# A change to a kernel

A Trainium2 kernel in raw Bass. Each change is traced through the code before it is run; then its result is given, and at the end why.

## The inputs

From the reference program:

~~~python
kernel_name = 'mk_adj_resnorm_d1_adj_r2_12a254'
_drawn_inputs = setup_inputs
def setup_inputs(seed: int=0):
    np.random.seed(seed)
    _w = jnp.asarray
    def _rec_inputs():
        import jax
        import jax.numpy as jnp
        _gk = jax.random.key(seed)
        x = 7.22e-05 + 1 * jax.random.normal(jax.random.fold_in(_gk, 1), (4096, 512), jnp.float32)
        _a = jax.random.bernoulli(jax.random.fold_in(_gk, 2), 0.00195312, (4096, 4096))
        _a = jnp.logical_or(_a, jnp.swapaxes(_a, -1, -2))
        _a = jnp.logical_or(_a, jnp.eye(4096, dtype=bool))
        _af = _a.astype(jnp.float32)
        adj = _af
        return (x, adj)
    x, adj = _rec_inputs()
    def _L0_gnn_setup():
        import jax, jax.numpy as jnp
        import numpy as np
        N = 4096
        D = 512
        key = jax.random.key(seed)
        ks = jax.random.split(key, 13)
        w_scale = 1.0 / np.sqrt(D)
        inp = {'query': jax.random.normal(ks[0], (N, D), dtype=jnp.float32), 'key': jax.random.normal(ks[1], (N, D), dtype=jnp.float32), 'value': jax.random.normal(ks[2], (N, D), dtype=jnp.float32), 'adj_matrix': jax.random.randint(ks[3], (N, N), 0, 2).astype(jnp.float32), 'Wq': jax.random.normal(ks[4], (D, D), dtype=jnp.float32) * w_scale, 'bq': jax.random.normal(ks[5], (D,), dtype=jnp.float32) * 0.01, 'Wk': jax.random.normal(ks[6], (D, D), dtype=jnp.float32) * w_scale, 'bk': jax.random.normal(ks[7], (D,), dtype=jnp.float32) * 0.01, 'Wv': jax.random.normal(ks[8], (D, D), dtype=jnp.float32) * w_scale, 'bv': jax.random.normal(ks[9], (D,), dtype=jnp.float32) * 0.01, 'Wm': jax.random.normal(ks[10], (D, D), dtype=jnp.float32) * w_scale, 'bm': jax.random.normal(ks[11], (D,), dtype=jnp.float32) * 0.01}
        return inp
    _L0_gnn_all = _L0_gnn_setup()
    _L0_gnn_in = {k: v for k, v in _L0_gnn_all.items() if k in ('key', 'value', 'Wq', 'bq', 'Wk', 'bk', 'Wv', 'bv', 'Wm', 'bm')}
    del _L0_gnn_all
    return {'x': x, 'adj': adj, 'L0_gnn_key': _L0_gnn_in['key'], 'L0_gnn_value': _L0_gnn_in['value'], 'L0_gnn_Wq': _L0_gnn_in['Wq'], 'L0_gnn_bq': _L0_gnn_in['bq'], 'L0_gnn_Wk': _L0_gnn_in['Wk'], 'L0_gnn_bk': _L0_gnn_in['bk'], 'L0_gnn_Wv': _L0_gnn_in['Wv'], 'L0_gnn_bv': _L0_gnn_in['bv'], 'L0_gnn_Wm': _L0_gnn_in['Wm'], 'L0_gnn_bm': _L0_gnn_in['bm']}
def setup_inputs(seed=0):
    import zlib
    import numpy as np
    out = dict(_drawn_inputs(seed))
    spreads = {}
    factors = {'L0_gnn_bq': 64.0, 'L0_gnn_bk': 64.0, 'L0_gnn_bv': 6.107, 'L0_gnn_bm': 5.687}
    for name, (base, spread) in spreads.items():
        noise = np.random.default_rng([zlib.crc32(name.encode()), seed]).standard_normal(out[name].shape)
        drawn = base * np.exp(spread * noise) if base else spread * noise
        out[name] = jnp.asarray(drawn.astype(out[name].dtype))
    for name, factor in factors.items():
        out[name] = (out[name] * factor).astype(out[name].dtype)
    return out
~~~

## The kernel

This version passes the check below. Parts that the changes do not touch are left out, as marked.

~~~python
from contextlib import ExitStack
import concourse.bass as bass
from concourse import mybir
ALU = mybir.AluOpType
ACT = mybir.ActivationFunctionType
AX = mybir.AxisListType
F32 = mybir.dt.float32
F32R = mybir.dt.float32r
BF16 = mybir.dt.bfloat16
I32 = mybir.dt.int32
P = 128
N = 4096
D = 512
C = D // P
W = 512
G = W // P
NB = N // W
SCALE = 1.0 / float(N) ** 0.5
CUT = 1e-5
MASKED = -1e9
EPS = 1e-5
LN_OPS = 5 + 3 * 3
def gnn_attention_kernel(nc, x, adj, xT, keyT, valT, Wq, Wk, Wv, WmT, bq, bk, bv, bm, ident_in,
                         q_scratch, out):
    adj_t = adj.rearrange("(b g p) (j m) -> b j g p m", g=G, p=P, m=W)
    x_t = x.rearrange("(b g p) d -> b p g d", g=G, p=P)
    out_t = out.rearrange("(b g p) d -> b p g d", g=G, p=P)
    with ExitStack() as ctx:
        def sb(name, shape, dt=F32, where=ctx):
            return where.enter_context(nc.sbuf_tensor(name, [P] + shape, dt))
        def sem(name):
            return ctx.enter_context(nc.semaphore(name))
        acc = ctx.enter_context(nc.psum_tensor("acc", [P, G, W], F32))
        ps_s = ctx.enter_context(nc.psum_tensor("ps_s", [P, 2, W], F32))
        ps_t = ctx.enter_context(nc.psum_tensor("ps_t", [P, 2, W], F32))
        ident = sb("ident", [P])
# ... lines 37 to 39 left out
        rbias = sb("rbias", [1])
        r_new = sb("r_new", [G])
        r_all = sb("r_all", [NB * G])
        mx, mx_tile, neg_mx = sb("mx", [G]), sb("mx_tile", [G]), sb("neg_mx", [G])
        esum, rowsum, rinv = sb("esum", [G]), sb("rowsum", [G]), sb("rinv", [G])
        ysum, ysq = sb("ysum", [G]), sb("ysq", [G])
        neg_mean, shift = sb("neg_mean", [G]), sb("shift", [G])
# ... lines 47 to 50 left out
        q_hl = sb("q_hl", [C, 2, W], F32R)
        adj_s = sb("adj_s", [G, W])
# ... lines 53 to 60 left out
            w1 = sb("w1", [D], F32, early)
            m_h, m_l = (sb(n, [C, D], F32R, early) for n in ("m_h", "m_l"))
            q_out = sb("q_out", [C, 2, W], F32R, early)
            wq_s, wk_s, wv_s, wm_s = (sb(n, [C, D], F32, early) for n in ("wq_s", "wk_s", "wv_s", "wm_s"))
# ... lines 65 to 68 left out
        t_s = sb("t_s", [G, NB, W])
# ... lines 70 to 73 left out
            lo.append(sb("lo1", [C, W], F32R, stream))
        prob = sb("prob", [G, W])
        p_h, p_l = sb("p_h", [2, W], F32R), sb("p_l", [2, W], F32R)
        v_h, v_l = sb("v_h", [2, D], F32R), sb("v_l", [2, D], F32R)
        wqk_in, wvm_in = sem("wqk_in"), sem("wvm_in")
        raw_in = [sem("raw_in0"), sem("raw_in1")]
        y_in = sem("y_in")
        q_in = sem("q_in")
        adj_in = [sem(f"adj_in{g}") for g in range(G)]
        q_stored = [sem(f"q_stored{c}") for c in range(C)]
        out_stored = sem("out_stored")
        reps = sem("reps")
        wmm = sem("wmm")
        w_hi = sem("w_hi")
        hi_done, lo_done = sem("hi_done"), sem("lo_done")
        group = sem("group")
        acc_free = sem("acc_free")
        q_hi = sem("q_hi")
        bias_moved = sem("bias_moved")
        r_part, r_done = sem("r_part"), sem("r_done")
# ... lines 94 to 98 left out
        sum_done = sem("sum_done")
        turned = sem("turned")
        ph_done, pl_done = sem("ph_done"), sem("pl_done")
        vh_done, vl_done = sem("vh_done"), sem("vl_done")
        pv_done = sem("pv_done")
        rinv_done = sem("rinv_done")
        acc_read = sem("acc_read")
        ln_op = sem("ln_op")
        sq_done = sem("sq_done")
        kh_done = sem("kh_done")
        ln_done = sem("ln_done")
        KEY0 = 2 * NB
        block = ctx.enter_context(nc.Block())
        @block.sync
        def _(sp):
            for dst, src in ((wq_s, Wq), (wk_s, Wk)):
                sp.dma_start(dst[:], src.rearrange("(c p) d -> p c d", p=P)).then_inc(wqk_in, 16)
            for dst, src in ((bq_c, bq), (bk_c, bk)):
                sp.dma_start(dst[:], src).then_inc(wqk_in, 16)
            sp.dma_start(raw[0][:], xT[0]).then_inc(raw_in[0], 16)
            for dst, src in ((wv_s, Wv), (wm_s, WmT)):
                sp.dma_start(dst[:], src.rearrange("(c p) d -> p c d", p=P)).then_inc(wvm_in, 16)
# ... lines 121 to 124 left out
            def load_raw(k, tile, number):
                sp.wait_ge(lo_done, number - 1)
                sp.dma_start(raw[k][:], tile).then_inc(raw_in[k], 16)
            def store_q(b):
                for c in range(C):
                    sp.wait_ge(acc_free, 2 * C + 4 * b + c + 1)
                    sp.dma_start(q_scratch[b, :, c], q_out[:, c].bitcast(F32)).then_inc(q_stored[c], 16)
# ... lines 132 to 138 left out
                    store_q(2 * pair + k)
            load_raw(0, valT[0], NB)
            x_rows(NB - 2)
            store_q(NB - 2)
            load_raw(1, keyT[0], NB + 1)
            store_q(NB - 1)
            for c in range(C):
                sp.wait_ge(q_stored[c], 16 * NB)
            sp.dma_start(q_hl[:].bitcast(F32), q_scratch[0]).then_inc(q_in, 16)
            for g in range(G):
                sp.dma_start(adj_s[:, g], adj_t[0, 0, g]).then_inc(adj_in[g], 16)
            def load_adj(b, j, t, groups=range(G)):
                for g in groups:
                    sp.wait_ge(t_done, 4 * t + g - 3)
                    sp.dma_start(adj_s[:, g], adj_t[b, j, g]).then_inc(adj_in[g], 16)
            def load_key(j, t):
                sp.wait_ge(lo_done, KEY0 + t)
                sp.dma_start(raw[0][:], keyT[j]).then_inc(raw_in[0], 16)
            with sp.Fori(1, NB) as j:
                load_raw(0, valT[j], 2 * j + NB)
                load_raw(1, keyT[j], 2 * j + NB + 1)
                load_adj(0, j, j)
            load_raw(0, keyT[0], KEY0 + NB)
            sp.wait_ge(acc_free, 2 * C + 8 * NB)
            sp.dma_start(y[:], x_t[0]).then_inc(y_in, 16)
            def open_block(b):
                load_adj(b, 0, NB * b, range(3))
                sp.wait_ge(group, 4 * KEY0 + 4 * NB * b)
                sp.dma_start(q_hl[:].bitcast(F32), q_scratch[b]).then_inc(q_in, 16)
                load_adj(b, 0, NB * b, range(3, G))
                load_key(1, NB * b + 1)
                load_adj(b, 1, NB * b + 1)
            def turn_y(b):
                sp.wait_ge(ln_done, 4 * b + 4)
                sp.dma_start(out_t[b], y[:]).then_inc(out_stored, 16)
                sp.wait_ge(out_stored, 16 * b + 16)
            def rest(b):
                with sp.Fori(2, NB) as j:
                    t = sp.snap(NB * b + j)
                    load_key(j, t)
                    load_adj(b, j, t)
            open_block(1)
            rest(1)
            with sp.Fori(2, NB) as b:
                load_key(0, NB * b)
                open_block(b)
                turn_y(b - 2)
                sp.dma_start(y[:], x_t[b - 1]).then_inc(y_in, 16)
                rest(b)
# ... lines 188 to 191 left out
        def _(pe):
            def times(out, a, b, start, stop, last=True):
                n = len(a)
                for i, ((ah, al), (bh, bl)) in enumerate(zip(a, b)):
                    pe.matmul(out, ah, bh, start=start and i == 0, stop=False, skip_group_check=True)
                    pe.matmul(out, ah, bl, start=False, stop=False, skip_group_check=True)
                    mm = pe.matmul(out, al, bh, start=False, stop=stop and i == n - 1, skip_group_check=True)
                return mm
            pe.wait_ge(wqk_in, 64)
            for c in range(C):
                for o in range(C):
                    mm = pe.matmul(acc[:, c], wq_s[:, o, c * P:(c + 1) * P], wk_s[:, o], start=o == 0, stop=o == C - 1)
                mm.then_inc(wmm, 1)
            pe.wait_ge(wvm_in, 80)
            for c in range(C):
                bank = (ps_s if c < 2 else ps_t)[:, c % 2]
# ... lines 208 to 236 left out
            with pe.Fori(0, NB // 2) as pair:
                for k in range(2):
                    project_x(k, 2 * pair + k)
            def project_value(k, j):
                pe.wait_ge(lo_done, NB + 2 * j + 1)
                for e in range(G):
                    pe.wait_ge(acc_free, 4 * NB + 4 * j + e + 5)
                    cols = slice(e * P, (e + 1) * P)
# ... lines 245 to 250 left out
                rows = slice(g * P, (g + 1) * P)
                times(ps_s[:, g % 2], [(q_hl[:, c, 0, rows], q_hl[:, c, 1, rows]) for c in range(C)],
                      [(hi[k][:, c], lo[k][:, c]) for c in range(C)], True, True).then_inc(group, 1)
            def turn(u, c):
                if c == 0:
                    pe.wait_ge(exp_done, 4 * u + 4)
                for g in range(G):
                    mm = pe.transpose(ps_t[:, c % 2, g * P:(g + 1) * P], prob[:, g, c * P:(c + 1) * P], ident[:])
                mm.then_inc(turned, 1)
            def product(u, c, first):
                pe.wait_ge(pl_done, 4 * u + c + 1)
                pe.wait_ge(vl_done, 4 * u + c + 1)
                for g in range(G):
                    rows = slice(g * P, (g + 1) * P)
                    mm = times(acc[:, g], [(p_h[:, c % 2, rows], p_l[:, c % 2, rows])],
                               [(v_h[:, c % 2], v_l[:, c % 2])], first and c == 0, False)
                mm.then_inc(pv_done, 1)
            def step(u, first=False, results=None):
                for g in range(3):
                    scores(0, u + NB, g, KEY0 + NB + u)
                turn(u, 0)
# ... lines 272 to 276 left out
                    product(u, c, first)
                    if c < 2:
                        turn(u, c + 2)
            def last_step(u, first=False, more=True):
                if first:
                    pe.wait_ge(sq_done, 4 * (NB - 1))
                for c in range(4):
                    product(u, c, first)
                    if c < 2:
                        turn(u, c + 2)
                    elif more:
                        turn(u + 1, c - 2)
            with pe.Fori(0, NB) as j:
                project_value(0, j)
                for g in range(G):
                    if g == 0:
                        pe.wait_ge(q_in, 16)
                    scores(1, j, g, NB + 1 + 2 * j)
            pe.wait_ge(q_in, 32)
            step(0, first=True)
            with pe.Fori(0, NB - 2) as b:
                with pe.Fori(1, NB) as j:
                    step(pe.snap(NB * b + j))
                pe.wait_ge(q_in, 16 * b + 48)
                step(pe.snap(NB * b + NB), first=True, results=4 * b + 4)
            with pe.Fori(1, NB) as j:
                step(pe.snap(NB * (NB - 2) + j))
            last = NB * (NB - 1)
            turn(last, 0)
            turn(last, 1)
            last_step(last, first=True)
            with pe.Fori(1, NB - 1) as j:
                last_step(pe.snap(last + j))
            last_step(last + NB - 1, more=False)
        @block.scalar
        def _(act):
            def split_hi(k, number, loads, groups, pieces=range(1)):
                act.wait_ge(raw_in[k], 16 * loads)
                if groups is not None:
                    act.wait_ge(group, groups)
                act.activation(hi[k][:], raw[k][:], ACT.Copy).then_inc(hi_done, 1)
# ... lines 318 to 340 left out
            def magnitude(t, g):
                act.wait_ge(s_read, 4 * t + g + 3)
                act.activation(mag[:, g % 2], adj_s[:, g], ACT.Abs).then_inc(mag_done, 1)
            def exps(u, b, j):
                act.wait_ge(mx_done, b + 1)
                act.wait_ge(turned, 4 * u)
                act.wait_ge(sum_done, u)
                for g in range(G):
                    act.activation(prob[:, g], t_s[:, g, j], ACT.Exp, bias=neg_mx[:, g:g + 1],
                                   accum_out=esum[:, g:g + 1]).then_inc(exp_done, 1)
            def v_part(u, j, c):
                if not (isinstance(u, int) and u == 0 and c < 2):
                    act.wait_ge(pv_done, 4 * u + c - 1)
                act.activation(v_h[:, c % 2], v_s[:, 4 * j + c], ACT.Copy).then_inc(vh_done, 1)
            def p_part(u, c):
                act.wait_ge(turned, 4 * u + c + 1)
                act.activation(p_h[:, c % 2], ps_t[:, c % 2], ACT.Copy).then_inc(ph_done, 1)
            def key_part(u, c):
                if c == 0:
                    act.wait_ge(raw_in[0], 16 * (6 + NB + u))
                    act.wait_ge(group, 4 * KEY0 + 4 * NB + 4 + 4 * u)
                act.activation(hi[0][:, c], raw[0][:, c], ACT.Copy).then_inc(kh_done, 1)
            def squares(b, g):
                if g == 0:
                    act.wait_ge(ln_op, LN_OPS * b + 1)
                act.activation(acc[:, g], y[:, g], ACT.Square, bias=neg_mean[:, g:g + 1],
                               accum_out=ysq[:, g:g + 1]).then_inc(sq_done, 1)
            def normalised(b):
                act.wait_ge(ln_op, LN_OPS * b + LN_OPS)
                for g in range(G):
                    act.activation(y[:, g], y[:, g], ACT.Identity, bias=shift[:, g:g + 1],
                                   scale=rs[:, g:g + 1]).then_inc(ln_done, 1)
            def step(u, b, j, finish=None, with_scores=True, ahead=True):
                if with_scores:
                    v_part(u, j, 0)
                    v_part(u, j, 1)
                exps(u, b, j)
                if finish is not None:
                    squares(finish, 0)
                    squares(finish, 1)
                if with_scores:
                    magnitude(u + NB, 0)
                if finish is not None:
                    squares(finish, 2)
                    squares(finish, 3)
                if with_scores:
                    magnitude(u + NB, 1)
                    p_part(u, 0)
                    magnitude(u + NB, 2)
                    p_part(u, 1)
                    magnitude(u + NB, 3)
                else:
                    for c in range(2):
                        v_part(u, j, c)
                        p_part(u, c)
                if ahead:
                    key_part(u, 0)
                    key_part(u, 1)
                v_part(u, j, 2)
                p_part(u, 2)
                if ahead:
                    key_part(u, 2)
                    key_part(u, 3)
                v_part(u, j, 3)
                p_part(u, 3)
                if finish is not None:
                    normalised(finish)
            with act.Fori(0, NB) as j:
                split_hi(1, None, j + NB // 2 + 1, 8 * j + 4 * NB)
                split_hi(0, None, j + NB // 2 + 2, 8 * j + 4 * NB + 4)
                for g in range(G):
                    magnitude(j, g)
            step(0, 0, 0)
            with act.Fori(0, NB - 2) as b:
                with act.Fori(1, NB) as j:
                    step(act.snap(NB * b + j), b, j)
                step(act.snap(NB * b + NB), b + 1, 0, finish=b)
            with act.Fori(1, NB - 1) as j:
                step(act.snap(NB * (NB - 2) + j), NB - 2, j)
            step(NB * (NB - 1) - 1, NB - 2, NB - 1, ahead=False)
            step(NB * (NB - 1), NB - 1, 0, finish=NB - 2, with_scores=False, ahead=False)
            with act.Fori(1, NB) as j:
                step(act.snap(NB * (NB - 1) + j), NB - 1, j, with_scores=False, ahead=False)
            for g in range(G):
                squares(NB - 1, g)
            normalised(NB - 1)
        @block.vector
        def _(dve):
            def minus_hi(lo_part, whole, hi_part):
                return dve.tensor_tensor(lo_part, whole, hi_part.bitcast(F32), ALU.subtract)
            def split_lo(k, number):
                dve.wait_ge(hi_done, number + 1)
                minus_hi(lo[k][:], raw[k][:], hi[k][:]).then_inc(lo_done, 1)
            dve.memset(ones[:], 1.0).then_inc(reps, 1)
            dve.wait_ge(wqk_in, 64)
            dve.wait_ge(wvm_in, 80)
            dve.wait_ge(reps, 1)
            for o in range(C):
# ... lines 439 to 460 left out
            with dve.Fori(0, NB // 2) as pair:
                for k in range(2):
                    b = 2 * pair + k
                    split_lo(1 - k, b + 1)
                    dve.wait_ge(y_in, 16 * b + 16)
                    for g in range(G):
                        dve.tensor_tensor_reduce(y[:, g], y[:, g], w1[:], 1.0, 0.0, ALU.mult, ALU.add,
                                                 r_new[:, g:g + 1]).then_inc(r_part, 1)
                    dve.wait_ge(r_part, 4 * b + 4)
                    dve.tensor_scalar(r_all[:, bass.ds(4 * b, G)], r_new[:], rbias[:, 0:1], None,
                                      ALU.add).then_inc(r_done, 1)
                    for c in range(C):
                        dve.wait_ge(q_hi, 4 * b + c + 1)
                        dve.scalar_tensor_tensor(q_out[:, c, 1], acc[:, c], qbias[:, c:c + 1],
                                                 q_out[:, c, 0].bitcast(F32), ALU.add,
                                                 ALU.subtract).then_inc(acc_free, 1)
            dve.wait_ge(r_done, NB)
            dve.tensor_copy(vbias[:], vbias_early[:]).then_inc(bias_moved, 1)
            dve.wait_ge(bias_moved, 1)
            def v_tile(j, last=False):
                for c in range(G):
                    dve.wait_ge(group, 4 * NB + 8 * j + (G if last else c + 1))
                    dve.tensor_tensor(v_s[:, bass.ds(4 * j + c, 1)], acc[:, c], vbias[:], ALU.add).then_inc(acc_free, 1)
            def weighted(b, t, g, groups):
                dve.wait_ge(group, groups)
                dve.wait_ge(adj_in[g], 16 * t + 16)
                dve.scalar_tensor_tensor(adj_s[:, g], ps_s[:, g % 2], r_all[:, bass.ds(4 * b + g, 1)],
                                         adj_s[:, g], ALU.add, ALU.mult).then_inc(s_read, 1)
# ... lines 489 to 494 left out
            def tile_maximum(j, g, first):
                dve.drain()
                dve.tensor_reduce((mx if first else mx_tile)[:, g:g + 1], t_s[:, g, j], AX.X,
                                  ALU.max).then_inc(mx_part, 2 if first and g == G - 1 else 1)
            def maximum(t, first=False):
                if not first:
                    dve.wait_ge(mx_part, 5 * t + 4)
                    dve.tensor_tensor(mx[:], mx[:], mx_tile[:], ALU.max).then_inc(mx_part, 1)
            def block_maximum(b):
                dve.wait_ge(mx_part, 5 * NB * (b + 1))
                dve.tensor_scalar(neg_mx[:], mx[:], -1.0, None, ALU.mult).then_inc(mx_done, 1)
            def v_part(u, j, c):
                dve.wait_ge(vh_done, 4 * u + c + 1)
                minus_hi(v_l[:, c % 2], v_s[:, 4 * j + c], v_h[:, c % 2]).then_inc(vl_done, 1)
            def p_part(u, c):
                dve.wait_ge(ph_done, 4 * u + c + 1)
                minus_hi(p_l[:, c % 2], ps_t[:, c % 2], p_h[:, c % 2]).then_inc(pl_done, 1)
            def key_part(u, c):
                dve.wait_ge(kh_done, 4 * u + c + 1)
                low = minus_hi(lo[0][:, c], raw[0][:, c], hi[0][:, c])
                if c == C - 1:
                    low.then_inc(lo_done, 1)
# ... lines 517 to 520 left out
                else:
                    dve.wait_ge(sum_done, u)
                    dve.tensor_tensor(rowsum[:], rowsum[:], esum[:], ALU.add).then_inc(sum_done, 1)
            def take_out(b, g):
                if g == 0:
                    dve.wait_ge(sum_done, NB * b + NB)
                    dve.reciprocal(rinv[:], rowsum[:]).then_inc(rinv_done, 1)
                    dve.wait_ge(rinv_done, b + 1)
                    dve.wait_ge(pv_done, 4 * NB * b + 4 * NB)
                    dve.wait_ge(y_in, 16 * (NB + b + 1))
# ... lines 531 to 556 left out
            def ln_steps(b, steps):
                if b is not None:
                    for n in steps:
                        ln_step(b, n)
            def step(u, b, j, first=False, finish=None, ahead=True):
                t = u + NB
                scored = 4 * KEY0 + 4 * NB + 4 * u
                if finish is not None:
                    take_out(finish, 0)
                    take_out(finish, 1)
                v_part(u, j, 0)
                if finish is None:
                    v_part(u, j, 1)
                weighted(b + 1, t, 0, scored + 1)
                if finish is not None:
                    take_out(finish, 2)
                    take_out(finish, 3)
                    ln_step(finish, 1)
                sums(u, first)
                masked(j, t, 0)
                weighted(b + 1, t, 1, scored + 2)
                if finish is not None:
                    v_part(u, j, 1)
                tile_maximum(j, 0, first)
                masked(j, t, 1)
                weighted(b + 1, t, 2, scored + 3)
                tile_maximum(j, 1, first)
                p_part(u, 0)
                masked(j, t, 2)
                weighted(b + 1, t, 3, scored + 4)
                ln_steps(finish, (2,))
                p_part(u, 1)
                ln_steps(finish, (3,))
                tile_maximum(j, 2, first)
                ln_steps(finish, (4,))
                masked(j, t, 3)
                ln_steps(finish, (5,))
                tile_maximum(j, 3, first)
                ln_steps(finish, (6,))
                v_part(u, j, 2)
                ln_steps(finish, (7,))
                p_part(u, 2)
                ln_steps(finish, (8,))
                if ahead:
                    for c in range(2):
                        key_part(u, c)
                        ln_steps(finish, (9 + c,))
                v_part(u, j, 3)
                ln_steps(finish, (11,))
                p_part(u, 3)
                ln_steps(finish, (12,))
                if ahead:
                    for c in range(2, 4):
                        key_part(u, c)
                        ln_steps(finish, (11 + c,))
                maximum(t, first)
            def last_step(u, j, first=False, finish=None):
                if finish is not None:
                    for g in range(G):
                        take_out(finish, g)
                    ln_step(finish, 1)
                sums(u, first)
                for c in range(4):
                    v_part(u, j, c)
                    p_part(u, c)
                ln_steps(finish, range(2, LN_OPS + 1))
            def first_scores(j, first=False, last=False):
                split_lo(1, NB + 2 * j + 1)
                v_tile(j, last)
                split_lo(0, NB + 2 * j + 2)
                for g in range(G):
                    weighted(0, j, g, 4 * NB + 4 + 8 * j + g + 1)
                    if g:
                        tile_maximum(j, g - 1, first)
                    masked(j, j, g)
                tile_maximum(j, G - 1, first)
                maximum(j, first)
            first_scores(0, first=True)
            with dve.Fori(1, NB - 1) as j:
                first_scores(j)
            first_scores(NB - 1, last=True)
            block_maximum(0)
            step(0, 0, 0, first=True)
            with dve.Fori(0, NB - 2) as b:
                with dve.Fori(1, NB) as j:
                    step(dve.snap(NB * b + j), b, j)
                block_maximum(b + 1)
                step(dve.snap(NB * b + NB), b + 1, 0, first=True, finish=b)
            with dve.Fori(1, NB - 1) as j:
                step(dve.snap(NB * (NB - 2) + j), NB - 2, j)
            step(NB * (NB - 1) - 1, NB - 2, NB - 1, ahead=False)
            block_maximum(NB - 1)
            last_step(NB * (NB - 1), 0, first=True, finish=NB - 2)
            with dve.Fori(1, NB) as j:
                last_step(dve.snap(NB * (NB - 1) + j), j)
            for g in range(G):
                take_out(NB - 1, g)
            ln_steps(NB - 1, range(1, LN_OPS + 1))
def kernel(x, adj, L0_gnn_key, L0_gnn_value, L0_gnn_Wq, L0_gnn_bq, L0_gnn_Wk, L0_gnn_bk,
# ... lines 656 to 674 left out
    args = [nc.dram_tensor(f"in_{n}_dram", a.shape, F32, kind="ExternalInput").ap() for n, a in arrays.items()]
    q_scratch = nc.dram_tensor("q_scratch", (NB, P, C, 2, W), F32, kind="Internal").ap()
    out = nc.dram_tensor("out_dram", (N, D), F32, kind="ExternalOutput").ap()
# ... lines 678 to 681 left out
~~~

## The check

Each version is built for the chip and then run in the instruction-level simulator with its race detector on. The run must end, and the outputs must be finite and agree with the reference within bounds. A version can fail by a data race, a semaphore race, a deadlock, NaN or inf, wrong values, a read of memory that it has not written, or a refusal by the build. The simulator fills memory that was never written with NaN and refuses most reads of bytes that still belong to an earlier tile.

## Change 1, to the kernel above

~~~diff
--- before.py
+++ after.py
@@ -75,7 +75,8 @@
         prob = sb("prob", [G, W])
         p_h, p_l = sb("p_h", [2, W], F32R), sb("p_l", [2, W], F32R)
         v_h, v_l = sb("v_h", [2, D], F32R), sb("v_l", [2, D], F32R)
-        wqk_in, wvm_in = sem("wqk_in"), sem("wvm_in")
+        wqk_in = [sem(f"wqk_in{o}") for o in range(C)]
+        wvm_in, b_in = sem("wvm_in"), sem("b_in")
         raw_in = [sem("raw_in0"), sem("raw_in1")]
         y_in = sem("y_in")
         q_in = sem("q_in")
@@ -111,10 +112,11 @@
         block = ctx.enter_context(nc.Block())
         @block.sync
         def _(sp):
-            for dst, src in ((wq_s, Wq), (wk_s, Wk)):
-                sp.dma_start(dst[:], src.rearrange("(c p) d -> p c d", p=P)).then_inc(wqk_in, 16)
+            for o in range(C):
+                for dst, src in ((wq_s, Wq), (wk_s, Wk)):
+                    sp.dma_start(dst[:, o], src[o * P:(o + 1) * P]).then_inc(wqk_in[o], 16)
             for dst, src in ((bq_c, bq), (bk_c, bk)):
-                sp.dma_start(dst[:], src).then_inc(wqk_in, 16)
+                sp.dma_start(dst[:], src).then_inc(b_in, 16)
             sp.dma_start(raw[0][:], xT[0]).then_inc(raw_in[0], 16)
             for dst, src in ((wv_s, Wv), (wm_s, WmT)):
                 sp.dma_start(dst[:], src.rearrange("(c p) d -> p c d", p=P)).then_inc(wvm_in, 16)
@@ -139,14 +141,14 @@
                     store_q(2 * pair + k)
             load_raw(0, valT[0], NB)
             x_rows(NB - 2)
+            for g in range(G):
+                sp.dma_start(adj_s[:, g], adj_t[0, 0, g]).then_inc(adj_in[g], 16)
+            for c in range(C):
+                sp.wait_ge(q_stored[c], 16)
+            sp.dma_start(q_hl[:].bitcast(F32), q_scratch[0]).then_inc(q_in, 16)
             store_q(NB - 2)
             load_raw(1, keyT[0], NB + 1)
             store_q(NB - 1)
-            for c in range(C):
-                sp.wait_ge(q_stored[c], 16 * NB)
-            sp.dma_start(q_hl[:].bitcast(F32), q_scratch[0]).then_inc(q_in, 16)
-            for g in range(G):
-                sp.dma_start(adj_s[:, g], adj_t[0, 0, g]).then_inc(adj_in[g], 16)
             def load_adj(b, j, t, groups=range(G)):
                 for g in groups:
                     sp.wait_ge(t_done, 4 * t + g - 3)
@@ -154,18 +156,22 @@
             def load_key(j, t):
                 sp.wait_ge(lo_done, KEY0 + t)
                 sp.dma_start(raw[0][:], keyT[j]).then_inc(raw_in[0], 16)
-            with sp.Fori(1, NB) as j:
+            def load_q(b):
+                sp.wait_ge(group, 4 * (KEY0 + NB * b - (1 if isinstance(b, int) else 0)))
+                sp.dma_start(q_hl[:].bitcast(F32), q_scratch[b]).then_inc(q_in, 16)
+            with sp.Fori(1, NB - 1) as j:
                 load_raw(0, valT[j], 2 * j + NB)
                 load_raw(1, keyT[j], 2 * j + NB + 1)
                 load_adj(0, j, j)
+            load_raw(0, keyT[NB - 1], KEY0 + NB - 2)
+            load_adj(0, NB - 1, NB - 1)
+            load_raw(1, valT[NB - 1], KEY0 + NB - 1)
+            for c in range(C):
+                sp.wait_ge(q_stored[c], 16 * NB)
+            load_q(1)
             load_raw(0, keyT[0], KEY0 + NB)
-            sp.wait_ge(acc_free, 2 * C + 8 * NB)
-            sp.dma_start(y[:], x_t[0]).then_inc(y_in, 16)
-            def open_block(b):
-                load_adj(b, 0, NB * b, range(3))
-                sp.wait_ge(group, 4 * KEY0 + 4 * NB * b)
-                sp.dma_start(q_hl[:].bitcast(F32), q_scratch[b]).then_inc(q_in, 16)
-                load_adj(b, 0, NB * b, range(3, G))
+            load_adj(1, 0, NB)
+            def second_tile(b):
                 load_key(1, NB * b + 1)
                 load_adj(b, 1, NB * b + 1)
             def turn_y(b):
@@ -177,11 +183,16 @@
                     t = sp.snap(NB * b + j)
                     load_key(j, t)
                     load_adj(b, j, t)
-            open_block(1)
+            second_tile(1)
+            sp.wait_ge(acc_free, 2 * C + 8 * NB)
+            sp.dma_start(y[:], x_t[0]).then_inc(y_in, 16)
             rest(1)
             with sp.Fori(2, NB) as b:
                 load_key(0, NB * b)
-                open_block(b)
+                load_adj(b, 0, NB * b, range(3))
+                load_q(b)
+                load_adj(b, 0, NB * b, range(3, G))
+                second_tile(b)
                 turn_y(b - 2)
                 sp.dma_start(y[:], x_t[b - 1]).then_inc(y_in, 16)
                 rest(b)
@@ -197,11 +208,12 @@
                     pe.matmul(out, ah, bl, start=False, stop=False, skip_group_check=True)
                     mm = pe.matmul(out, al, bh, start=False, stop=stop and i == n - 1, skip_group_check=True)
                 return mm
-            pe.wait_ge(wqk_in, 64)
-            for c in range(C):
-                for o in range(C):
+            for o in range(C):
+                pe.wait_ge(wqk_in[o], 32)
+                for c in range(C):
                     mm = pe.matmul(acc[:, c], wq_s[:, o, c * P:(c + 1) * P], wk_s[:, o], start=o == 0, stop=o == C - 1)
-                mm.then_inc(wmm, 1)
+                    if o == C - 1:
+                        mm.then_inc(wmm, 1)
             pe.wait_ge(wvm_in, 80)
             for c in range(C):
                 bank = (ps_s if c < 2 else ps_t)[:, c % 2]
@@ -237,8 +249,8 @@
             with pe.Fori(0, NB // 2) as pair:
                 for k in range(2):
                     project_x(k, 2 * pair + k)
-            def project_value(k, j):
-                pe.wait_ge(lo_done, NB + 2 * j + 1)
+            def project_value(k, j, number):
+                pe.wait_ge(lo_done, number + 1)
                 for e in range(G):
                     pe.wait_ge(acc_free, 4 * NB + 4 * j + e + 5)
                     cols = slice(e * P, (e + 1) * P)
@@ -251,21 +263,24 @@
                 rows = slice(g * P, (g + 1) * P)
                 times(ps_s[:, g % 2], [(q_hl[:, c, 0, rows], q_hl[:, c, 1, rows]) for c in range(C)],
                       [(hi[k][:, c], lo[k][:, c]) for c in range(C)], True, True).then_inc(group, 1)
-            def turn(u, c):
+            probs = (prob, adj_s)
+            def turn(u, c, source=prob):
                 if c == 0:
                     pe.wait_ge(exp_done, 4 * u + 4)
                 for g in range(G):
-                    mm = pe.transpose(ps_t[:, c % 2, g * P:(g + 1) * P], prob[:, g, c * P:(c + 1) * P], ident[:])
+                    mm = pe.transpose(ps_t[:, c % 2, g * P:(g + 1) * P], source[:, g, c * P:(c + 1) * P], ident[:])
                 mm.then_inc(turned, 1)
-            def product(u, c, first):
+            def product(u, c, first, taken=None):
                 pe.wait_ge(pl_done, 4 * u + c + 1)
                 pe.wait_ge(vl_done, 4 * u + c + 1)
                 for g in range(G):
+                    if taken is not None and c == 0:
+                        pe.wait_ge(acc_read, taken - G + g + 1)
                     rows = slice(g * P, (g + 1) * P)
                     mm = times(acc[:, g], [(p_h[:, c % 2, rows], p_l[:, c % 2, rows])],
                                [(v_h[:, c % 2], v_l[:, c % 2])], first and c == 0, False)
                 mm.then_inc(pv_done, 1)
-            def step(u, first=False, results=None):
+            def step(u, first=False, results=None, more=False):
                 for g in range(3):
                     scores(0, u + NB, g, KEY0 + NB + u)
                 turn(u, 0)
@@ -277,21 +292,24 @@
                     product(u, c, first)
                     if c < 2:
                         turn(u, c + 2)
-            def last_step(u, first=False, more=True):
-                if first:
-                    pe.wait_ge(sq_done, 4 * (NB - 1))
+                    elif more:
+                        turn(u + 1, c - 2, adj_s)
+            def last_step(u, k, first=False, more=True):
                 for c in range(4):
-                    product(u, c, first)
+                    product(u, c, first, taken=4 * (NB - 1) if first else None)
                     if c < 2:
-                        turn(u, c + 2)
+                        turn(u, c + 2, probs[k])
                     elif more:
-                        turn(u + 1, c - 2)
-            with pe.Fori(0, NB) as j:
-                project_value(0, j)
+                        turn(u + 1, c - 2, probs[1 - k])
+            with pe.Fori(0, NB - 1) as j:
+                project_value(0, j, NB + 2 * j)
                 for g in range(G):
                     if g == 0:
                         pe.wait_ge(q_in, 16)
                     scores(1, j, g, NB + 1 + 2 * j)
+            for g in range(G):
+                scores(0, NB - 1, g, KEY0 + NB - 2)
+            project_value(1, NB - 1, KEY0 + NB - 1)
             pe.wait_ge(q_in, 32)
             step(0, first=True)
             with pe.Fori(0, NB - 2) as b:
@@ -299,15 +317,17 @@
                     step(pe.snap(NB * b + j))
                 pe.wait_ge(q_in, 16 * b + 48)
                 step(pe.snap(NB * b + NB), first=True, results=4 * b + 4)
-            with pe.Fori(1, NB) as j:
+            with pe.Fori(1, NB - 1) as j:
                 step(pe.snap(NB * (NB - 2) + j))
             last = NB * (NB - 1)
-            turn(last, 0)
-            turn(last, 1)
-            last_step(last, first=True)
-            with pe.Fori(1, NB - 1) as j:
-                last_step(pe.snap(last + j))
-            last_step(last + NB - 1, more=False)
+            step(last - 1, more=True)
+            last_step(last, 1, first=True)
+            last_step(last + 1, 0)
+            with pe.Fori(1, NB // 2 - 1) as pair:
+                last_step(pe.snap(last + 2 * pair), 1)
+                last_step(pe.snap(last + 2 * pair + 1), 0)
+            last_step(last + NB - 2, 1)
+            last_step(last + NB - 1, 0, more=False)
         @block.scalar
         def _(act):
             def split_hi(k, number, loads, groups, pieces=range(1)):
@@ -341,12 +361,12 @@
             def magnitude(t, g):
                 act.wait_ge(s_read, 4 * t + g + 3)
                 act.activation(mag[:, g % 2], adj_s[:, g], ACT.Abs).then_inc(mag_done, 1)
-            def exps(u, b, j):
+            def exps(u, b, j, to=prob, turns=None):
                 act.wait_ge(mx_done, b + 1)
-                act.wait_ge(turned, 4 * u)
+                act.wait_ge(turned, 4 * u if turns is None else turns)
                 act.wait_ge(sum_done, u)
                 for g in range(G):
-                    act.activation(prob[:, g], t_s[:, g, j], ACT.Exp, bias=neg_mx[:, g:g + 1],
+                    act.activation(to[:, g], t_s[:, g, j], ACT.Exp, bias=neg_mx[:, g:g + 1],
                                    accum_out=esum[:, g:g + 1]).then_inc(exp_done, 1)
             def v_part(u, j, c):
                 if not (isinstance(u, int) and u == 0 and c < 2):
@@ -360,39 +380,32 @@
                     act.wait_ge(raw_in[0], 16 * (6 + NB + u))
                     act.wait_ge(group, 4 * KEY0 + 4 * NB + 4 + 4 * u)
                 act.activation(hi[0][:, c], raw[0][:, c], ACT.Copy).then_inc(kh_done, 1)
-            def squares(b, g):
+            def squares(b, g, to=acc):
                 if g == 0:
                     act.wait_ge(ln_op, LN_OPS * b + 1)
-                act.activation(acc[:, g], y[:, g], ACT.Square, bias=neg_mean[:, g:g + 1],
+                act.activation(to[:, g], y[:, g], ACT.Square, bias=neg_mean[:, g:g + 1],
                                accum_out=ysq[:, g:g + 1]).then_inc(sq_done, 1)
             def normalised(b):
                 act.wait_ge(ln_op, LN_OPS * b + LN_OPS)
                 for g in range(G):
                     act.activation(y[:, g], y[:, g], ACT.Identity, bias=shift[:, g:g + 1],
                                    scale=rs[:, g:g + 1]).then_inc(ln_done, 1)
-            def step(u, b, j, finish=None, with_scores=True, ahead=True):
-                if with_scores:
-                    v_part(u, j, 0)
-                    v_part(u, j, 1)
+            def step(u, b, j, finish=None, ahead=True):
+                v_part(u, j, 0)
+                v_part(u, j, 1)
                 exps(u, b, j)
                 if finish is not None:
                     squares(finish, 0)
                     squares(finish, 1)
-                if with_scores:
-                    magnitude(u + NB, 0)
+                magnitude(u + NB, 0)
                 if finish is not None:
                     squares(finish, 2)
                     squares(finish, 3)
-                if with_scores:
-                    magnitude(u + NB, 1)
-                    p_part(u, 0)
-                    magnitude(u + NB, 2)
-                    p_part(u, 1)
-                    magnitude(u + NB, 3)
-                else:
-                    for c in range(2):
-                        v_part(u, j, c)
-                        p_part(u, c)
+                magnitude(u + NB, 1)
+                p_part(u, 0)
+                magnitude(u + NB, 2)
+                p_part(u, 1)
+                magnitude(u + NB, 3)
                 if ahead:
                     key_part(u, 0)
                     key_part(u, 1)
@@ -401,15 +414,41 @@
                 if ahead:
                     key_part(u, 2)
                     key_part(u, 3)
+                if not ahead:
+                    exps(u + 1, b + 1, 0, adj_s, turns=4 * u)
                 v_part(u, j, 3)
                 p_part(u, 3)
                 if finish is not None:
                     normalised(finish)
-            with act.Fori(0, NB) as j:
+            probs = (prob, adj_s)
+            def last_exps(u, j, k):
+                exps(u, NB - 1, j, probs[k], turns=4 * u - 4)
+            def last_step(u, j, k, finish=None, more=True):
+                v_part(u, j, 0)
+                p_part(u, 0)
+                if more:
+                    last_exps(u + 1, j + 1, 1 - k)
+                v_part(u, j, 1)
+                p_part(u, 1)
+                if finish is not None:
+                    for g in range(G):
+                        squares(finish, g, q_hl[:, :, 0])
+                v_part(u, j, 2)
+                p_part(u, 2)
+                if finish is not None:
+                    normalised(finish)
+                v_part(u, j, 3)
+                p_part(u, 3)
+            with act.Fori(0, NB - 1) as j:
                 split_hi(1, None, j + NB // 2 + 1, 8 * j + 4 * NB)
                 split_hi(0, None, j + NB // 2 + 2, 8 * j + 4 * NB + 4)
                 for g in range(G):
                     magnitude(j, g)
+            split_hi(1, None, NB + NB // 2, 4 * (KEY0 + NB - 2))
+            for g in range(G):
+                magnitude(NB - 1, g)
+            split_hi(0, None, NB + NB // 2 + 1, 4 * (KEY0 + NB - 1))
+            act.wait_ge(group, 4 * (KEY0 + NB))
             step(0, 0, 0)
             with act.Fori(0, NB - 2) as b:
                 with act.Fori(1, NB) as j:
@@ -417,12 +456,17 @@
                 step(act.snap(NB * b + NB), b + 1, 0, finish=b)
             with act.Fori(1, NB - 1) as j:
                 step(act.snap(NB * (NB - 2) + j), NB - 2, j)
-            step(NB * (NB - 1) - 1, NB - 2, NB - 1, ahead=False)
-            step(NB * (NB - 1), NB - 1, 0, finish=NB - 2, with_scores=False, ahead=False)
-            with act.Fori(1, NB) as j:
-                step(act.snap(NB * (NB - 1) + j), NB - 1, j, with_scores=False, ahead=False)
+            last = NB * (NB - 1)
+            step(last - 1, NB - 2, NB - 1, ahead=False)
+            last_step(last, 0, 1, finish=NB - 2)
+            last_step(last + 1, 1, 0)
+            with act.Fori(1, NB // 2 - 1) as pair:
+                last_step(act.snap(last + 2 * pair), 2 * pair, 1)
+                last_step(act.snap(last + 2 * pair + 1), 2 * pair + 1, 0)
+            last_step(last + NB - 2, NB - 2, 1)
+            last_step(last + NB - 1, NB - 1, 0, more=False)
             for g in range(G):
-                squares(NB - 1, g)
+                squares(NB - 1, g, q_hl[:, :, 1])
             normalised(NB - 1)
         @block.vector
         def _(dve):
@@ -432,7 +476,7 @@
                 dve.wait_ge(hi_done, number + 1)
                 minus_hi(lo[k][:], raw[k][:], hi[k][:]).then_inc(lo_done, 1)
             dve.memset(ones[:], 1.0).then_inc(reps, 1)
-            dve.wait_ge(wqk_in, 64)
+            dve.wait_ge(b_in, 32)
             dve.wait_ge(wvm_in, 80)
             dve.wait_ge(reps, 1)
             for o in range(C):
@@ -463,23 +507,22 @@
                     b = 2 * pair + k
                     split_lo(1 - k, b + 1)
                     dve.wait_ge(y_in, 16 * b + 16)
-                    for g in range(G):
-                        dve.tensor_tensor_reduce(y[:, g], y[:, g], w1[:], 1.0, 0.0, ALU.mult, ALU.add,
-                                                 r_new[:, g:g + 1]).then_inc(r_part, 1)
-                    dve.wait_ge(r_part, 4 * b + 4)
-                    dve.tensor_scalar(r_all[:, bass.ds(4 * b, G)], r_new[:], rbias[:, 0:1], None,
-                                      ALU.add).then_inc(r_done, 1)
                     for c in range(C):
+                        dve.tensor_tensor_reduce(y[:, c], y[:, c], w1[:], 1.0, 0.0, ALU.mult, ALU.add,
+                                                 r_new[:, c:c + 1]).then_inc(r_part, 1)
                         dve.wait_ge(q_hi, 4 * b + c + 1)
                         dve.scalar_tensor_tensor(q_out[:, c, 1], acc[:, c], qbias[:, c:c + 1],
                                                  q_out[:, c, 0].bitcast(F32), ALU.add,
                                                  ALU.subtract).then_inc(acc_free, 1)
+                    dve.wait_ge(r_part, 4 * b + 4)
+                    dve.tensor_scalar(r_all[:, bass.ds(4 * b, G)], r_new[:], rbias[:, 0:1], None,
+                                      ALU.add).then_inc(r_done, 1)
             dve.wait_ge(r_done, NB)
             dve.tensor_copy(vbias[:], vbias_early[:]).then_inc(bias_moved, 1)
             dve.wait_ge(bias_moved, 1)
             def v_tile(j, last=False):
                 for c in range(G):
-                    dve.wait_ge(group, 4 * NB + 8 * j + (G if last else c + 1))
+                    dve.wait_ge(group, 4 * (KEY0 + NB) if last else 4 * NB + 8 * j + c + 1)
                     dve.tensor_tensor(v_s[:, bass.ds(4 * j + c, 1)], acc[:, c], vbias[:], ALU.add).then_inc(acc_free, 1)
             def weighted(b, t, g, groups):
                 dve.wait_ge(group, groups)
@@ -521,10 +564,11 @@
                 else:
                     dve.wait_ge(sum_done, u)
                     dve.tensor_tensor(rowsum[:], rowsum[:], esum[:], ALU.add).then_inc(sum_done, 1)
+            def invert_sums(b):
+                dve.wait_ge(sum_done, NB * b + NB)
+                dve.reciprocal(rinv[:], rowsum[:]).then_inc(rinv_done, 1)
             def take_out(b, g):
                 if g == 0:
-                    dve.wait_ge(sum_done, NB * b + NB)
-                    dve.reciprocal(rinv[:], rowsum[:]).then_inc(rinv_done, 1)
                     dve.wait_ge(rinv_done, b + 1)
                     dve.wait_ge(pv_done, 4 * NB * b + 4 * NB)
                     dve.wait_ge(y_in, 16 * (NB + b + 1))
@@ -562,80 +606,95 @@
                 t = u + NB
                 scored = 4 * KEY0 + 4 * NB + 4 * u
                 if finish is not None:
-                    take_out(finish, 0)
-                    take_out(finish, 1)
+                    invert_sums(finish)
+                    for g in range(G):
+                        take_out(finish, g)
+                    ln_step(finish, 1)
                 v_part(u, j, 0)
                 if finish is None:
                     v_part(u, j, 1)
                 weighted(b + 1, t, 0, scored + 1)
                 if finish is not None:
-                    take_out(finish, 2)
-                    take_out(finish, 3)
-                    ln_step(finish, 1)
+                    v_part(u, j, 1)
                 sums(u, first)
                 masked(j, t, 0)
                 weighted(b + 1, t, 1, scored + 2)
-                if finish is not None:
-                    v_part(u, j, 1)
                 tile_maximum(j, 0, first)
                 masked(j, t, 1)
                 weighted(b + 1, t, 2, scored + 3)
+                p_part(u, 0)
                 tile_maximum(j, 1, first)
-                p_part(u, 0)
                 masked(j, t, 2)
                 weighted(b + 1, t, 3, scored + 4)
+                p_part(u, 1)
                 ln_steps(finish, (2,))
-                p_part(u, 1)
+                tile_maximum(j, 2, first)
                 ln_steps(finish, (3,))
-                tile_maximum(j, 2, first)
+                masked(j, t, 3)
                 ln_steps(finish, (4,))
-                masked(j, t, 3)
+                tile_maximum(j, 3, first)
+                if not ahead:
+                    maximum(t, first)
+                    block_maximum(b + 1)
                 ln_steps(finish, (5,))
-                tile_maximum(j, 3, first)
+                v_part(u, j, 2)
                 ln_steps(finish, (6,))
-                v_part(u, j, 2)
+                p_part(u, 2)
                 ln_steps(finish, (7,))
-                p_part(u, 2)
-                ln_steps(finish, (8,))
                 if ahead:
                     for c in range(2):
                         key_part(u, c)
-                        ln_steps(finish, (9 + c,))
+                        ln_steps(finish, (8 + c,))
                 v_part(u, j, 3)
+                ln_steps(finish, (10,))
+                p_part(u, 3)
                 ln_steps(finish, (11,))
-                p_part(u, 3)
-                ln_steps(finish, (12,))
                 if ahead:
-                    for c in range(2, 4):
-                        key_part(u, c)
-                        ln_steps(finish, (11 + c,))
-                maximum(t, first)
+                    key_part(u, 2)
+                    ln_steps(finish, (12,))
+                    key_part(u, 3)
+                    ln_steps(finish, (13,))
+                    maximum(t, first)
+                    ln_steps(finish, (14,))
             def last_step(u, j, first=False, finish=None):
+                if finish is not None:
+                    invert_sums(finish)
+                    dve.wait_ge(rinv_done, finish + 1)
+                sums(u, first)
+                v_part(u, j, 0)
+                p_part(u, 0)
                 if finish is not None:
                     for g in range(G):
                         take_out(finish, g)
-                    ln_step(finish, 1)
-                sums(u, first)
-                for c in range(4):
-                    v_part(u, j, c)
-                    p_part(u, c)
+                v_part(u, j, 1)
+                p_part(u, 1)
+                ln_steps(finish, (1,))
+                v_part(u, j, 2)
+                p_part(u, 2)
                 ln_steps(finish, range(2, LN_OPS + 1))
-            def first_scores(j, first=False, last=False):
-                split_lo(1, NB + 2 * j + 1)
-                v_tile(j, last)
-                split_lo(0, NB + 2 * j + 2)
+                v_part(u, j, 3)
+                p_part(u, 3)
+            def first_scores(j, groups, first=False):
                 for g in range(G):
-                    weighted(0, j, g, 4 * NB + 4 + 8 * j + g + 1)
+                    weighted(0, j, g, groups + g + 1)
                     if g:
                         tile_maximum(j, g - 1, first)
                     masked(j, j, g)
                 tile_maximum(j, G - 1, first)
                 maximum(j, first)
-            first_scores(0, first=True)
+            def first_tiles(j, first=False):
+                split_lo(1, NB + 2 * j + 1)
+                v_tile(j)
+                split_lo(0, NB + 2 * j + 2)
+                first_scores(j, 4 * NB + 4 + 8 * j, first)
+            first_tiles(0, first=True)
             with dve.Fori(1, NB - 1) as j:
-                first_scores(j)
-            first_scores(NB - 1, last=True)
+                first_tiles(j)
+            split_lo(1, KEY0 + NB - 1)
+            first_scores(NB - 1, 4 * (KEY0 + NB - 2))
             block_maximum(0)
+            split_lo(0, KEY0 + NB)
+            v_tile(NB - 1, last=True)
             step(0, 0, 0, first=True)
             with dve.Fori(0, NB - 2) as b:
                 with dve.Fori(1, NB) as j:
@@ -645,10 +704,10 @@
             with dve.Fori(1, NB - 1) as j:
                 step(dve.snap(NB * (NB - 2) + j), NB - 2, j)
             step(NB * (NB - 1) - 1, NB - 2, NB - 1, ahead=False)
-            block_maximum(NB - 1)
             last_step(NB * (NB - 1), 0, first=True, finish=NB - 2)
             with dve.Fori(1, NB) as j:
                 last_step(dve.snap(NB * (NB - 1) + j), j)
+            invert_sums(NB - 1)
             for g in range(G):
                 take_out(NB - 1, g)
             ln_steps(NB - 1, range(1, LN_OPS + 1))
~~~

### Trace

1. Hunks in order, with NB=8, C=G=4, KEY0=16.
 - Semaphores: `wqk_in` becomes four semaphores; `b_in` is new.
 - SP start: Wq and Wk arrive in row blocks; the biases signal `b_in`.
 - SP after the x phase: adj tile 0 and `q_hl` block 0 load before `store_q(6)` and `store_q(7)`. The wait falls from `16 * NB` to 16.
 - SP first phase: the loop stops at j=6; key 7 goes to raw[0], value 7 to raw[1]. `q_stored >= 128` now stands before `load_q(1)`. `open_block` is dismantled and the y load moves.
 - PE: weight product with o outermost; tile 7 scores before its value; alternating `prob`/`adj_s`; per-bank `acc_read` waits.
 - ACT: exps one step early, squares into `q_hl`, a split last tile.
 - DVE: `b_in` wait, `r_done` later, `invert_sums` separate, reordered steps.

2. Weight product. Each `wqk_in[o]` receives two DMAs of 16, and PE waits for 32, so both have landed. The loop opens `acc[:, 0]` to `acc[:, 3]` together, each [P,512] fp32, one 2 KiB bank. The Trainium skill's PSUM page clears has_written per bank and quadrant, so four groups in four banks do not disturb each other. `wmm` still reaches 1 to 4 in c order. DVE waits for both biases through `b_in` 32; its following lines are partly left out, so a direct DVE read of `wq_s` or `wk_s` cannot be judged.

3. Does `q_stored[c] >= 16` identify store 0? Store 5 was issued earlier on SP behind `acc_free`. How ACT guards its rewriting of `q_out` lies in omitted lines; a reuse wait there would serialize stores per c. The DRAM read of block 0 then follows store 0.

4. What else did `q_stored >= 128` order? `q_out` is allocated with `early`, while `t_s` is allocated after those names with the default `ctx`, and `vbias_early` is copied to `vbias` once the x phase ends. The late buffers reuse early space. Known early bytes per partition: w1 2048, m_h and m_l 8192 each, q_out 16384, four weights 32768, in all 67584. Late: t_s is 4*8*512*4 = 65536; v_s is indexed up to 4*7+3 = 31 with 2048 bytes each, another 65536. Exact placement is in omitted lines, but these sizes cover the region containing `q_out`. If vbias and v_s come first, `q_out` at about 18 to 34 KiB is under v_s entries 8 to 15, tiles j=2 and 3.

5. In the passing code SP waits for 128 on every `q_stored[c]`, then loads `q_hl` and increments `q_in`. PE waits `q_in >= 16` before the first scores. Value tile 1, and every `t_s` write, comes after those scores. Thus store 7's reads of `q_out` finished before that space was rewritten.

6. In the new code `q_in` reaches 16 from a load issued before `store_q(6)` and `store_q(7)`. Store 7 waits for `acc_free` 8+28+c+1 and only then starts to read `q_out[:, c]`. Which later wait sees its completion? The SP loop for j=1..6 waits `lo_done` and `t_done` only. `q_stored >= 128` comes after that loop and gates `load_q(1)` and the SP DMAs behind it. PE's loop runs tiles 0..6 on `q_in >= 16`, and DVE writes v_s entries 0..27 and t_s tiles 0..6 behind `group`, `adj_in` and `mag` waits. None is a wait on store 7's own semaphore, `q_stored`.

7. Could queue order close it? Value 2's load is issued after store 7 on SP, and its `raw_in` wait leads to v_s tile 2. The Trainium skill's DMA page states that completion is not FIFO per issuing engine and that a completion semaphore is the ordering an author has. A SOW does trail earlier writes on its own SDMA engine, and the page warns that a later k = 1 DMA's semaphore says nothing about an earlier k = 16 DMA's other 15 engines. So no wait on store 7's own semaphore orders the DMA read of `q_out` before DVE's write to the same bytes. The time gap is large, so wrong values are unlikely.

8. Last first-phase tile. Raw[0] loads: four x, values 0..6, key 7 = 12, matching ACT's j=6 count `j + 6`. Raw[1]: four x, keys 0..6, value 7 = 12, matching `NB + NB // 2`. Key 7 is split number 22, `lo_done` 23; PE waits 23. Value 7 is number 23, `lo_done` 24; PE waits 24. Groups are 88 before, 92 after scores, 96 after the value. `load_q(1)` waits 92, when block 0 has no remaining `q_hl` reads. ACT waits 96 before writing `prob`. These counts agree.

9. Deadlock in the first phase? `load_adj(1, 0, NB)` waits `t_done` 29..32, from tile 7, whose inputs are already issued. `load_key(1, 9)` waits `lo_done` 25, reached by `split_lo(0, 24)`. The y reload waits `acc_free` 72, reached by the last `v_tile`. No cycle.

10. Delayed `r_done`: `acc_free` for b needs `q_hi`, which at most needs store b-1, already issued. A wait on `r_done` in omitted `x_rows` would delay SP but not close a cycle.

11. Last block. Exps for u=56 write `adj_s` after mx_done 8, and `block_maximum(7)` follows all masks. Exps for 57 write `prob` after turned 224, so tile 55 has been transposed. PE uses adj_s, prob alternately, matching ACT. `product(56, 0)` waits acc_read 25..28, supplied by DVE after p_part(56,0), which needs only turned 225. No circular wait.

12. Squares into `q_hl[:, g, 0]` come after turned 226, behind all scores on in-order PE. Square writes SBUF, legal for ACT. `ln_op` 1 precedes DVE's wait for v_part 2, and `normalised` precedes v_part 3 while DVE finishes its LN steps before that part. Sums are inverted before `rowsum` is overwritten, with `rinv_done` waited.

13. Weighing: the handoffs of the last tile and last block close by count. The fault met is the lost `q_stored` edge from store 7's read of `q_out` to DVE's writes into reused space. It rests on the inferred aliasing, and on a detector that does not take queue order as completion order. The forecast is a data race; otherwise the version would pass.

Verdict before the run: it fails with a data race (chance of passing: 40 in 100).

### Result

The version passed the check.

## Why change 1 passed

A near version failed with a data race:

~~~text
RaceCondition: Single-core race (core 0)
WRITE(v_h) without proper synchronization with prior op READ(lo1) which is PE instruction #1168, but this WRITE is only synchronized with PE instructions through #1165.
Prior Instruction I-928 :  PE Matmult out=[dt.float32@acc_set:[[2048, 128], [1, 512]]] in=[dt.float32r@wvm_h_set:[[2048, 128], [1, 512]], dt.float32r@lo1_set:[[2048, 128], [1, 128]]] start_tensor_calc=False stop_tensor_calc=False tile_size=(128, 128) tile_position=(0, 0) 
Current Instruction I-2380 : ACT Activation out=[dt.float32r@v_h_set:[[1024, 128], [1, 512]]] in=[dt.float32@v_s_set:[[16384, 128], [1, 512]], 0, 1, 0] func=ActivationFunctionType.Copy  update:S[vh_done]++1
~~~

From that version to this one:

~~~diff
--- before.py
+++ after.py
@@ -449,4 +449,5 @@
                 magnitude(NB - 1, g)
             split_hi(0, None, NB + NB // 2 + 1, 4 * (KEY0 + NB - 1))
+            act.wait_ge(group, 4 * (KEY0 + NB))
             step(0, 0, 0)
             with act.Fori(0, NB - 2) as b:
@@ -564,8 +565,9 @@
                     dve.wait_ge(sum_done, u)
                     dve.tensor_tensor(rowsum[:], rowsum[:], esum[:], ALU.add).then_inc(sum_done, 1)
+            def invert_sums(b):
+                dve.wait_ge(sum_done, NB * b + NB)
+                dve.reciprocal(rinv[:], rowsum[:]).then_inc(rinv_done, 1)
             def take_out(b, g):
                 if g == 0:
-                    dve.wait_ge(sum_done, NB * b + NB)
-                    dve.reciprocal(rinv[:], rowsum[:]).then_inc(rinv_done, 1)
                     dve.wait_ge(rinv_done, b + 1)
                     dve.wait_ge(pv_done, 4 * NB * b + 4 * NB)
@@ -605,4 +607,5 @@
                 scored = 4 * KEY0 + 4 * NB + 4 * u
                 if finish is not None:
+                    invert_sums(finish)
                     for g in range(G):
                         take_out(finish, g)
@@ -655,4 +658,7 @@
                     ln_steps(finish, (14,))
             def last_step(u, j, first=False, finish=None):
+                if finish is not None:
+                    invert_sums(finish)
+                    dve.wait_ge(rinv_done, finish + 1)
                 sums(u, first)
                 v_part(u, j, 0)
@@ -702,4 +708,5 @@
             with dve.Fori(1, NB) as j:
                 last_step(dve.snap(NB * (NB - 1) + j), j)
+            invert_sums(NB - 1)
             for g in range(G):
                 take_out(NB - 1, g)
~~~

The fragile place is the first `step(0, 0, 0)` on ACT. `lo1` is allocated in `stream`; `v_h` comes later in `ctx`, and the message shows the two share bytes. ACT's `v_part` skips its `pv_done` wait when `u == 0 and c < 2`, so `v_h` is written with no wait of its own. The change moves value tile 7 to index 1, so `project_value(1, NB - 1, KEY0 + NB - 1)` reads `lo1` after the tile 7 scores, between `group` 92 and 96. ACT's last `split_hi` waits only for 92. `act.wait_ge(group, 4 * (KEY0 + NB))` waits for 96, which PE reaches after the whole projection.

The near version lacks that line. Its message has ACT synchronized through PE #1165, likely the last scores matmul. #1168 is then the third of the `times` triple, the one with `al` stationary: it names `lo1` beside `wvm_h`.

In the kernel before the change, value 7 used index 0, and `lo1` was last read by the tile 7 scores. ACT's `magnitude` waits on `s_read` from `weighted`, likely covering them.

The rule comes from the message: a write to reused bytes must be synchronized with the earlier read.

The trace in hindsight. Step 8 recorded "ACT waits 96 before writing `prob`" but did not ask what the wait protects. ACT's first write in `step` is `v_h`, in `v_part(u, j, 0)`, ahead of `exps`. The `stream` allocation of `lo1`, the later `v_h` and the skipped `pv_done` wait were printed and would have shown the real risk.

The forecast rested on steps 4 to 7. "these sizes cover the region containing `q_out`" assumed a placement that the printed lines do not fix. Step 7 named a later SP load whose `raw_in` wait leads to tile 2, and step 13 took the checker to reject that order. The run reported no such race. Whether the placement or queue order explains that is not shown.

The passing version still has the weaker wait. If the bytes do overlap, safety on a chip stays open (not run).

To carry over. When a change moves a tile's last read to another buffer, find which later buffers reuse its bytes, and check that their first writer, especially one whose wait is skipped on the first trip, waits for that read.
